# Setup-phase semaphore target in the mixer block of a Mamba / cross-attention / expert decoder layer

A Trainium2 kernel in raw Bass, reviewed for correctness before it was run.

## The reference

~~~python
import numpy as np
import jax
import jax.numpy as jnp
def _softmax(x, axis=-1):
    return jax.nn.softmax(x, axis=axis)
def _gelu(x):
    return jax.nn.gelu(x, approximate=True)
def _silu(x):
    return jax.nn.silu(x)
def _sigmoid(x):
    return jax.nn.sigmoid(x)
def _layernorm(x, axis=-1, eps=1e-05):
    m = jnp.mean(x, axis=axis, keepdims=True)
    v = jnp.var(x, axis=axis, keepdims=True)
    return (x - m) / jnp.sqrt(v + eps)
def _scatter_add(tgt, idx, src, axis=0):
    return tgt.at[idx].add(src)
def _segment_sum(src, seg, n):
    return jax.ops.segment_sum(src, seg, n)
kernel_name = 'mk_decoder_postln_d1_seqx_r4_25ef60'
def setup_inputs(seed: int=0):
    np.random.seed(seed)
    _w = jnp.asarray
    def _rec_inputs():
        import jax
        import jax.numpy as jnp
        _rk = jax.random.key(seed)
        x = -0.0002928 + 1 * jax.random.normal(jax.random.fold_in(_rk, 1), (32, 256, 256), jnp.float32)
        _lenS = 256 - jax.random.randint(jax.random.fold_in(_rk, 7), (32,), 0, max(1, 256 // 4) + 1, jnp.int32)
        _lenS2 = 256 - jax.random.randint(jax.random.fold_in(_rk, 8), (32,), 0, max(1, 256 // 4) + 1, jnp.int32)
        _ctx_1024P = jax.random.normal(jax.random.fold_in(_rk, 11), (32, 16, 256), jnp.float32)
        _ctx_1024c = jax.random.dirichlet(jax.random.fold_in(_rk, 511), 0.3 * jnp.ones((16,), jnp.float32), (32, 256))
        _ctx_1024t = jnp.einsum('bsk,bkd->bsd', _ctx_1024c, _ctx_1024P)
        _ctx_1024t = _ctx_1024t * jax.lax.rsqrt(jnp.mean(jnp.square(_ctx_1024t)) + 1e-12) * 0.953939
        ctx_1024 = -1.39393e-06 + 0.999914 * (_ctx_1024t + 0.3 * jax.random.normal(jax.random.fold_in(_rk, 611), (32, 256, 256), jnp.float32))
        return (x, ctx_1024)
    x, ctx_1024 = _rec_inputs()
    def _L0_attn_setup():
        import jax, jax.numpy as jnp
        import numpy as np
        CHUNK = 64
        key = jax.random.key(seed)
        ks = jax.random.split(key, 8)
        d_model, d_inner, n_state, dt_rank, k = (256, 512, 16, 64, 3)
        B, L = (2, 256)
        s = 0.02
        return {'x': jax.random.normal(ks[0], (B, L, d_model), jnp.float32), 'W_in': jax.random.normal(ks[1], (2 * d_inner, d_model), jnp.float32) * s, 'b_in': jnp.zeros((2 * d_inner,), jnp.float32), 'conv_w': jax.random.normal(ks[2], (d_inner, 1, k), jnp.float32) * s, 'conv_b': jnp.zeros((d_inner,), jnp.float32), 'W_x': jax.random.normal(ks[3], (dt_rank + 2 * n_state, d_inner), jnp.float32) * s, 'W_dt': jax.random.normal(ks[4], (d_inner, dt_rank), jnp.float32) * s, 'b_dt': jnp.zeros((d_inner,), jnp.float32), 'A_log': jax.random.normal(ks[5], (d_inner, n_state), jnp.float32), 'W_out': jax.random.normal(ks[6], (d_model, d_inner), jnp.float32) * s, 'b_out': jnp.zeros((d_model,), jnp.float32)}
    _L0_attn_all = _L0_attn_setup()
    _L0_attn_in = {k: v for k, v in _L0_attn_all.items() if k in ('W_in', 'b_in', 'conv_w', 'conv_b', 'W_x', 'W_dt', 'b_dt', 'A_log', 'W_out', 'b_out')}
    del _L0_attn_all
    def _L0_xattn_setup():
        import jax, jax.numpy as jnp
        import numpy as np
        D_MODEL = 256
        N_HEADS = 16
        D_K = D_MODEL // N_HEADS
        key = jax.random.key(seed)
        ks = jax.random.split(key, 11)
        B, S = (2, 512)
        scale = 1.0 / np.sqrt(D_MODEL)
        return {'query': jax.random.normal(ks[0], (B, S, D_MODEL), jnp.float32), 'key': jax.random.normal(ks[1], (B, S, D_MODEL), jnp.float32), 'value': jax.random.normal(ks[2], (B, S, D_MODEL), jnp.float32), 'w_q': jax.random.normal(ks[3], (D_MODEL, D_MODEL), jnp.float32) * scale, 'b_q': jnp.zeros((D_MODEL,), jnp.float32), 'w_k': jax.random.normal(ks[4], (D_MODEL, D_MODEL), jnp.float32) * scale, 'b_k': jnp.zeros((D_MODEL,), jnp.float32), 'w_v': jax.random.normal(ks[5], (D_MODEL, D_MODEL), jnp.float32) * scale, 'b_v': jnp.zeros((D_MODEL,), jnp.float32), 'w_o': jax.random.normal(ks[6], (D_MODEL, D_MODEL), jnp.float32) * scale, 'b_o': jnp.zeros((D_MODEL,), jnp.float32)}
    _L0_xattn_all = _L0_xattn_setup()
    _L0_xattn_in = {k: v for k, v in _L0_xattn_all.items() if k in ('w_q', 'b_q', 'w_k', 'b_k', 'w_v', 'b_v', 'w_o', 'b_o')}
    del _L0_xattn_all
    def _L0_ffn_setup():
        import jax, jax.numpy as jnp
        import numpy as np
        D_MODEL = 256
        D_FF = 704
        N_EXPERTS = 8
        key = jax.random.key(seed)
        k_in, k1, k2, k3 = jax.random.split(key, 4)
        scale = 0.02
        inputs = jax.random.normal(k_in, (4, N_EXPERTS * 512, D_MODEL), dtype=jnp.float32)
        w1 = jax.random.normal(k1, (N_EXPERTS, D_MODEL, D_FF), dtype=jnp.float32) * scale
        w3 = jax.random.normal(k3, (N_EXPERTS, D_MODEL, D_FF), dtype=jnp.float32) * scale
        w2 = jax.random.normal(k2, (N_EXPERTS, D_FF, D_MODEL), dtype=jnp.float32) * scale
        return {'inputs': inputs, 'w1': w1, 'w3': w3, 'w2': w2}
    _L0_ffn_all = _L0_ffn_setup()
    _L0_ffn_in = {k: v for k, v in _L0_ffn_all.items() if k in ('w1', 'w3', 'w2')}
    del _L0_ffn_all
    return {'x': x, 'ctx_1024': ctx_1024, 'L0_attn_W_in': _L0_attn_in['W_in'], 'L0_attn_b_in': _L0_attn_in['b_in'], 'L0_attn_conv_w': _L0_attn_in['conv_w'], 'L0_attn_conv_b': _L0_attn_in['conv_b'], 'L0_attn_W_x': _L0_attn_in['W_x'], 'L0_attn_W_dt': _L0_attn_in['W_dt'], 'L0_attn_b_dt': _L0_attn_in['b_dt'], 'L0_attn_A_log': _L0_attn_in['A_log'], 'L0_attn_W_out': _L0_attn_in['W_out'], 'L0_attn_b_out': _L0_attn_in['b_out'], 'L0_xattn_w_q': _L0_xattn_in['w_q'], 'L0_xattn_b_q': _L0_xattn_in['b_q'], 'L0_xattn_w_k': _L0_xattn_in['w_k'], 'L0_xattn_b_k': _L0_xattn_in['b_k'], 'L0_xattn_w_v': _L0_xattn_in['w_v'], 'L0_xattn_b_v': _L0_xattn_in['b_v'], 'L0_xattn_w_o': _L0_xattn_in['w_o'], 'L0_xattn_b_o': _L0_xattn_in['b_o'], 'L0_ffn_w1': _L0_ffn_in['w1'], 'L0_ffn_w3': _L0_ffn_in['w3'], 'L0_ffn_w2': _L0_ffn_in['w2']}
def reference(x, ctx_1024, L0_attn_W_in, L0_attn_b_in, L0_attn_conv_w, L0_attn_conv_b, L0_attn_W_x, L0_attn_W_dt, L0_attn_b_dt, L0_attn_A_log, L0_attn_W_out, L0_attn_b_out, L0_xattn_w_q, L0_xattn_b_q, L0_xattn_w_k, L0_xattn_b_k, L0_xattn_w_v, L0_xattn_b_v, L0_xattn_w_o, L0_xattn_b_o, L0_ffn_w1, L0_ffn_w3, L0_ffn_w2):
    import jax
    import jax.numpy as jnp
    def _L0_attn_ref(x, W_in, b_in, conv_w, conv_b, W_x, W_dt, b_dt, A_log, W_out, b_out):
        import jax, jax.numpy as jnp
        import numpy as np
        CHUNK = 64
        Bsz, L, _ = x.shape
        d_inner, n_state = A_log.shape
        dt_rank = W_dt.shape[1]
        k = conv_w.shape[-1]
        xr = x @ W_in.T + b_in
        xc, res = jnp.split(xr, 2, axis=-1)
        h = jnp.transpose(xc, (0, 2, 1))
        h = jax.lax.conv_general_dilated(h, conv_w, window_strides=(1,), padding=[(k - 1, 0)], dimension_numbers=('NCH', 'OIH', 'NCH'), feature_group_count=d_inner)
        h = h + conv_b[None, :, None]
        u = jax.nn.silu(jnp.transpose(h, (0, 2, 1)))
        xp = u @ W_x.T
        dlt, Bm, Cm = jnp.split(xp, [dt_rank, dt_rank + n_state], axis=-1)
        delta = jax.nn.softplus(dlt @ W_dt.T + b_dt)
        A = -jnp.exp(A_log)
        dA = jnp.exp(jnp.einsum('bld,dn->bldn', delta, A))
        dBu = jnp.einsum('bld,bln,bld->bldn', delta, Bm, u)
        nc = L // CHUNK
        dA_c = dA.reshape(Bsz, nc, CHUNK, d_inner, n_state).transpose(2, 0, 1, 3, 4)
        dBu_c = dBu.reshape(Bsz, nc, CHUNK, d_inner, n_state).transpose(2, 0, 1, 3, 4)
        C_c = Cm.reshape(Bsz, nc, CHUNK, n_state).transpose(2, 0, 1, 3)
        def step(carry, inp):
            a, bu, c = inp
            carry = a * carry + bu
            y = jnp.einsum('bkdn,bkn->bkd', carry, c)
            return (carry, y)
        init = jnp.zeros((Bsz, nc, d_inner, n_state), x.dtype)
        _, ys = jax.lax.scan(step, init, (dA_c, dBu_c, C_c))
        y = ys.transpose(1, 2, 0, 3).reshape(Bsz, L, d_inner)
        y = y * jax.nn.silu(res)
        return y @ W_out.T + b_out
    def _L0_xattn_ref(query, key, value, w_q, b_q, w_k, b_k, w_v, b_v, w_o, b_o):
        import jax, jax.numpy as jnp
        import numpy as np
        D_MODEL = 256
        N_HEADS = 16
        D_K = D_MODEL // N_HEADS
        B, S, _ = query.shape
        def proj(x, w, b):
            y = jnp.einsum('bsd,ed->bse', x, w) + b
            return y.reshape(B, -1, N_HEADS, D_K).transpose(0, 2, 1, 3)
        q = proj(query, w_q, b_q)
        k = proj(key, w_k, b_k)
        v = proj(value, w_v, b_v)
        scores = jnp.einsum('bhqd,bhkd->bhqk', q, k) / np.sqrt(D_K)
        attn = jax.nn.softmax(scores, axis=-1)
        out = jnp.einsum('bhqk,bhkd->bhqd', attn, v)
        out = out.transpose(0, 2, 1, 3).reshape(B, S, D_MODEL)
        out = jnp.einsum('bsd,ed->bse', out, w_o) + b_o
        return out
    def _L0_ffn_ref(inputs, w1, w3, w2):
        import jax, jax.numpy as jnp
        import numpy as np
        D_MODEL = 256
        D_FF = 704
        N_EXPERTS = 8
        B, T, D = inputs.shape
        E = w1.shape[0]
        C = T // E
        x = inputs.reshape(B, E, C, D)
        gate = jnp.einsum('becd,edf->becf', x, w1)
        up = jnp.einsum('becd,edf->becf', x, w3)
        h = jax.nn.silu(gate) * up
        out = jnp.einsum('becf,efd->becd', h, w2)
        return out.reshape(B, T, D)
    x = _layernorm(x + _L0_attn_ref(x, L0_attn_W_in, L0_attn_b_in, L0_attn_conv_w, L0_attn_conv_b, L0_attn_W_x, L0_attn_W_dt, L0_attn_b_dt, L0_attn_A_log, L0_attn_W_out, L0_attn_b_out), axis=-1)
    x = _layernorm(x + _L0_xattn_ref(x, ctx_1024, ctx_1024, L0_xattn_w_q, L0_xattn_b_q, L0_xattn_w_k, L0_xattn_b_k, L0_xattn_w_v, L0_xattn_b_v, L0_xattn_w_o, L0_xattn_b_o), axis=-1)
    x = _layernorm(x + _L0_ffn_ref(x, L0_ffn_w1, L0_ffn_w3, L0_ffn_w2), axis=-1)
    return x
_drawn_inputs = setup_inputs
def setup_inputs(seed=0):
    import zlib
    import numpy as np
    out = dict(_drawn_inputs(seed))
    spreads = {'L0_attn_b_in': (0.0, 0.8),
     'L0_attn_conv_b': (0.0, 0.8),
     'L0_attn_b_dt': (0.0, 0.8),
     'L0_attn_b_out': (0.0, 0.1),
     'L0_xattn_b_q': (0.0, 0.405),
     'L0_xattn_b_k': (0.0, 0.8),
     'L0_xattn_b_v': (0.0, 0.1),
     'L0_xattn_b_o': (0.0, 0.1)}
    factors = {'L0_attn_W_in': 8.0,
     'L0_attn_conv_w': 8.0,
     'L0_attn_W_x': 8.0,
     'L0_attn_W_dt': 8.0,
     'L0_attn_A_log': 8.0,
     'L0_attn_W_out': 8.0}
    for name, (base, spread) in spreads.items():
        noise = np.random.default_rng([zlib.crc32(name.encode()), seed]).standard_normal(out[name].shape)
        drawn = base * np.exp(spread * noise) if base else spread * noise
        out[name] = jnp.asarray(drawn.astype(out[name].dtype))
    for name, factor in factors.items():
        out[name] = (out[name] * factor).astype(out[name].dtype)
    return out
~~~

## The kernel before

This version deadlocked:

~~~text
DeadlockException: Deadlock detected!
simulate(): machine quiescent with 5 timeline(s) still parked — deadlock:
  core 0 I-16893: parked on SemWait { wait: SyncWait { sync_type: semaphore, id: 126, ant_name: Some("dA_ready"), wait_mode: sem_ge_imm, wait_value: Some(1), wait_reg: None }, receive_overhead_ns: 11 }
  core 0 I-25336: parked on SemWait { wait: SyncWait { sync_type: semaphore, id: 101, ant_name: Some("const_set_dve"), wait_mode: sem_ge_imm, wait_value: Some(21), wait_reg: None }, receive_overhead_ns: 12 }
  core 0 I-4827: parked on SemWait { wait: SyncWait { sync_type: semaphore, id: 118, ant_name: Some("delta_ready"), wait_mode: sem_ge_imm, wait_value: Some(2), wait_reg: None }, receive_overhead_ns: 8 }
  core 0 I-70: parked on SemWait { wait: SyncWait { sync_type: semaphore, id: 101, ant_name: Some("const_set_dve"), wait_mode: sem_ge_imm, wait_value: Some(21), wait_reg: None }, receive_overhead_ns: 0 }
  core 0 I-7997: parked on SemWait { wait: SyncWait { sync_type: semaphore, id: 101, ant_name: Some("const_set_dve"), wait_mode: sem_ge_imm, wait_value: Some(21), wait_reg: None }, receive_overhead_ns: 4 }
  Core 0: ACT is stuck at I-7997 (EventSemaphore, just before kernel.py:358): const_set_dve (Sem101) is 20 and must be >= 21. Everything found on this core that adds to it has run; DVE I-16891 (TensorTensor, kernel.py:500) is the last in program order.
[cut]
~~~

Parts that the change does not touch are left out, as marked.

~~~python
from contextlib import ExitStack
import numpy as np
import concourse.bass as bass
from concourse import mybir
F32 = mybir.dt.float32
F32R = mybir.dt.float32r
ALU = mybir.AluOpType
ACT = mybir.ActivationFunctionType
AX = mybir.AxisListType
P = 128
B, L, D = 32, 256, 256
DI, NS, RANK, TAPS = 512, 16, 64, 3
CH = 64
NCH = L // CH
ND = DI // P
KD = D // P
TT = L // P
H, DK = 16, 16
HG = 4
NG = H // HG
SK = 96
E, FF = 8, 704
FT = (FF + P - 1) // P
FL = FF - (FT - 1) * P
EC = L // E
ET = B * EC
EJ = ET // P
EPS = 1e-5
CT = 32
NU = DI // CT
QS = 4
NDA = 3
NB = 3
NH = 5
NPROB = 5
BC = 2 * L
EXP_LN = "natural_log_exp_and_others"
SLOTS = 16
O_CONV = 1
O_GATE = 2
O_SILU = 8
O_XP = 9
O_DT = 10
O_SP = 11
O_REP = 14
O_SCAN = 17
O_OUT = 36
O_N1 = 38
O_K = 32
O_X1T = 40
O_Q = 43
O_V = 44
O_LD = 45
O_S = 48
O_MT = 53
O_E = 57
O_PV = 61
O_ON = 63
O_ONT = 77
O_OF = 78
O_N2 = 79
STEPS_DEEP = (O_N2 + 1) // SLOTS
class Batch:
    def __init__(self, c):
        self.c, self.par = c, c % 2
    def value(self, per_batch, more):
        return self.c * per_batch + more
    def same_parity(self, per_batch):
        return (self.c // 2 + 1) * per_batch
    def ahead(self, n):
        return Batch(min(self.c + n, B - 1))
    def back(self, n):
        return Batch(self.c - n) if self.c >= n else None
def wait_all(eng, *waits):
    for sem, per, b, more in waits:
        if b is not None:
            eng.wait_ge(sem, b.value(per, more))
class Bank:
    def __init__(self):
        self.last = None
    def wait_read(self, eng):
        if self.last:
            sem, count = self.last
            eng.wait_ge(sem, count)
    def read_by(self, sem, per_batch, batch, more):
        self.last = (sem, batch.value(per_batch, more))
def run_steps(pieces, count, deep):
    by_slot = [[(o // SLOTS, f) for o, f in pieces if o % SLOTS == s] for s in range(SLOTS)]
    for t in range(count + deep):
        for slot in by_slot:
            for steps_back, piece in slot:
                if 0 <= t - steps_back < count:
                    piece(Batch(t - steps_back))
def of_batch(dram, b):
    return dram[b.c]
def mixers(nc, io, x2_dram, scratch):
    q_dram, k_dram, m_dram, d_dram, w_dram, bc_dram, x1_dram = scratch
    with ExitStack() as ctx:
        def sb(name, shape, dt=F32):
            return ctx.enter_context(nc.sbuf_tensor(name, shape, dt))
        def sem(name):
            return ctx.enter_context(nc.semaphore(name))
        w_gate = sb("w_gate", [P, KD, DI])
        w_conv = sb("w_conv", [P, TAPS, KD, DI])
        w_x = sb("w_x", [P, ND, RANK + 2 * NS])
        w_dt = sb("w_dt", [RANK + 2 * NS + 1, DI])
        w_out = sb("w_out", [P, ND, D])
        w_q, w_k, w_v, w_o = (sb(n, [P, KD, D]) for n in ("w_q", "w_k", "w_v", "w_o"))
        a_neg = sb("a_neg", [P, NU, QS])
        b_v = sb("b_v_rows", [P, D])
        bias = sb("bias", [P, BC + L], F32R)
        ident = sb("ident", [P, P])
        sel = sb("sel", [P, CT])
        eps_pad = sb("eps_pad", [P, 2])
        eps, pad = eps_pad[:, 0:1], eps_pad[:, 1:2]
        xT = sb("xT", [P, KD, TAPS - 1 + L])
        u = sb("u", [P, ND, L])
        gate = sb("gate", [P, 2, ND, L])
        xp = sb("xp", [RANK + 2 * NS + 1, L])
        delta = sb("delta", [P, ND, L])
        delta_r = sb("delta_r", [P, NU, L])
        w_r = sb("w_r", [P, NU, L])
        bc_r = sb("bc_r", [P, 2, 2, QS, L])
        dBu = sb("dBu", [P, NB, QS, L])
        h = sb("h", [P, NH, QS, L])
        g = sb("g", [P, ND, L])
        xt = sb("x_tok", [P, TT, D])
        r2 = sb("r2", [P, TT, D])
        st = sb("st", [P, 2, TT, 6])
        mv = sb("mean_var", [P, 2, TT, 2])
        rstd = sb("rstd", [P, 2, TT])
        nrstd = sb("nrstd", [P, 2, TT])
        shift = sb("shift", [P, 2, TT])
        x1T = sb("x1T", [P, KD, L])
        ctxT = sb("ctxT", [P, KD, L])
        parts = sb("parts", [P, 2, KD, L], F32R)
        v = sb("v", [P, 2, TT, H, 2 * DK])
        q_st = sb("q_st", [SK, H, L], F32R)
        k_st = sb("k_st", [SK, H, L], F32R)
        mx = sb("mx", [P, H, TT])
        m_rows = sb("m_rows", [HG * TT, 2, 2, P], F32R)
        probs = sb("probs", [P, NPROB, TT, L])
        oT = sb("oT", [P, 2, L])
        rsum = sb("rsum", [P, TT, HG])
        on = sb("on", [P, TT, D])
        onT = x1T
        def bank(name, shape):
            return ctx.enter_context(nc.psum_tensor(name, shape, F32))
        dA = [bank(f"dA_ps{i}", [P, 2, NCH, CH]) for i in range(NDA)]
        y_ps = bank("y_ps", [P, L])
        a_ps = bank("a_ps", [P, 2, L])
        f_ps = bank("f_ps", [P, 2, L])
        s_ps = bank("s_ps", [P, TT, L])
        st_ps = bank("st_ps", [P, TT, L])
        s_const = sem("const_loaded")
        s_const_v = sem("const_set_dve")
        s_const_a = sem("const_set_act")
        s_xT, s_ctxT, s_xtok = sem("xT_loaded"), sem("ctxT_loaded"), sem("x_tok_loaded")
        s_conv_mm, s_conv = sem("conv_done"), sem("conv_evacuated")
        s_gate_mm, s_gate = sem("gate_done"), sem("gate_evacuated")
        s_gsilu, s_u = sem("gate_silu_done"), sem("u_ready")
        s_xp_mm, s_xp = sem("x_proj_done"), sem("x_proj_evacuated")
        s_bc_st = sem("bc_in_dram")
        s_bc = [sem(f"bc_replicated_{i}") for i in range(2)]
        s_dt_mm, s_delta, s_w = sem("dt_proj_done"), sem("delta_ready"), sem("w_ready")
        s_d_st, s_w_st = sem("delta_in_dram"), sem("w_in_dram")
        s_rep = [sem(f"delta_w_replicated_{i}") for i in range(NU // 4)]
        s_dA, s_dBu = sem("dA_ready"), sem("dBu_ready")
        s_scan, s_hC = sem("scan_done"), sem("hC_done")
        s_sum = sem("states_summed")
        s_g = sem("gated")
        s_out_mm = sem("out_proj_done")
        s_r1, s_st1, s_mv1, s_ln1 = sem("residual1"), sem("stats1"), sem("moments1"), sem("ln1_steps")
        s_x1 = sem("x1_ready")
        s_x1_st, s_x1_ld = sem("x1_in_dram"), sem("x1_loaded")
        s_x1T_mm, s_x1T = sem("x1T_transposed"), sem("x1T_ready")
        s_q_mm, s_q_hi, s_q_lo = sem("q_done"), sem("q_high"), sem("q_low")
        s_k_mm, s_k_hi, s_k_lo = sem("k_done"), sem("k_high"), sem("k_low")
        s_v_mm, s_v = sem("v_done"), sem("v_ready")
        s_q_dram, s_k_dram = sem("q_in_dram"), sem("k_in_dram")
        s_stack = [sem(f"stack_loaded_{gr}") for gr in range(NG)]
        s_s_mm, s_max = sem("scores_done"), sem("max_done")
        s_mT_mm, s_m_hi, s_m_lo = sem("max_transposed"), sem("max_high"), sem("max_low")
        s_m_dram, s_m_row = sem("max_in_dram"), sem("max_rows_loaded")
        s_st_mm, s_exp = sem("scoresT_done"), sem("probs_ready")
        s_pv, s_oT = sem("pv_done"), sem("oT_evacuated")
        s_on_mm, s_rsum, s_on = sem("heads_transposed"), sem("rsum_ready"), sem("heads_normalised")
        s_onT_mm, s_onT = sem("onT_transposed"), sem("onT_ready")
        s_of_mm = sem("attn_out_done")
        s_r2, s_st2, s_mv2, s_ln2 = sem("residual2"), sem("stats2"), sem("moments2"), sem("ln2_steps")
        s_x2 = sem("x2_ready")
        s_x2_st = sem("x2_stored")
        w_xc, conv_rows = h[:, 0], dBu[:].rearrange("p a q t -> p (a q t)")[:, 0:TAPS * DI]
        odd = h[:, 3, 0, 0:1]
        rows, row_scales = (h[:, i].rearrange("p q t -> p (q t)")[:, 0:BC + L] for i in (1, 2))
        consts = [
            (w_gate[:], "w_gate"), (w_x[:], "w_x"), (w_dt[:], "w_dt"), (w_out[:], "w_out"), (w_q[:], "w_q"),
            (w_k[:], "w_k"), (w_v[:], "w_v"), (w_o[:], "w_o"), (a_neg[:], "a_log"), (ident[:], "ident"),
            (sel[:], "sel"), (odd, "odd"), (rows, "rows"), (row_scales, "row_scales"),
            (w_xc.rearrange("p q t -> p (q t)"), "w_xc"),
        ]
        N_CONST = len(consts) + 2
        N_SET = 9 + NDA + 3 + TAPS * KD
        STACK_DMAS = 9
        X2_DMAS = P // EC
        block = ctx.enter_context(nc.Block())
        @block.sync
        def _(sp):
            for tile, name in consts:
                sp.dma_start(tile, io[name]).then_inc(s_const, 16)
            sp.dma_start(b_v[:], io["b_v"].partition_broadcast(P)).then_inc(s_const, 16)
            sp.dma_start(conv_rows, io["conv_rows"].partition_broadcast(P)).then_inc(s_const, 16)
            sp.wait_ge(s_const_v, N_SET)
            def load_x(b):
                src = of_batch(io["xT"], b)
                wait_all(sp, (s_conv_mm, ND, b.back(1), ND), (s_gate_mm, ND, b.back(1), ND))
                sp.dma_start(xT[:, :, TAPS - 1:], src).then_inc(s_xT, 16)
            def bc_store(b):
                wait_all(sp, (s_xp, 1, b, 1), (s_bc[b.par], 32, b.back(2), 64 - 32 * b.par))
                sp.dma_start(bc_dram[b.par], xp[RANK:RANK + 2 * NS]).then_inc(s_bc_st, 16)
            def bc_load(b):
                wait_all(sp, (s_bc_st, 16, b, 16), (s_hC, NU, b.back(2), NU))
                rows = bc_dram[b.par].rearrange("(j a q) t -> j (a q t)", j=4, a=2)
                for j in range(4):
                    dst = bc_r[CT * j:CT * (j + 1), b.par].rearrange("p a q t -> p (a q t)")
                    sp.dma_start(dst, rows[j].partition_broadcast(CT)).then_inc(s_bc[b.par], 16)
            def delta_store(b):
                wait_all(sp, (s_delta, 2, b, 2), *[(s, 128, b.back(2), 128) for s in s_rep])
                sp.dma_start(d_dram[b.par], delta[:].rearrange("p k t -> p (k t)")).then_inc(s_d_st, 16)
            def w_store(b):
                wait_all(sp, (s_w, 1, b, 1), *[(s, 128, b.back(2), 128) for s in s_rep])
                sp.dma_start(w_dram[b.par], u[:].rearrange("p k t -> p (k t)")).then_inc(s_w_st, 16)
            def replicate(part):
                def piece(b):
                    tiles = slice(4 * part, 4 * (part + 1))
                    cols = slice(4 * L * part, 4 * L * (part + 1))
                    wait_all(sp, (s_d_st, 16, b, 16), (s_w_st, 16, b, 16),
                             (s_dA, 2 * NU, b.back(1), 8 * (part + 1)),
                             (s_dBu, NU, b.back(1), 4 * (part + 1)))
                    for tile, dram in ((delta_r, d_dram), (w_r, w_dram)):
                        src = dram[b.par].rearrange("(i s) c -> i (s c)", s=4)[:, cols]
                        for j in range(4):
                            dst = tile[CT * j:CT * (j + 1), tiles].rearrange("p g t -> p (g t)")
                            sp.dma_start(dst, src).then_inc(s_rep[part], 16)
                return piece
            def load_x_tok(b):
                src = of_batch(io["x_tok"], b)
                wait_all(sp, (s_x1T_mm, 1, b.back(1), 1), (s_x1_st, 16, b.back(1), 16))
                sp.dma_start(xt[:], src).then_inc(s_xtok, 16)
            def store_x1(b):
                dst = of_batch(x1_dram, b)
                wait_all(sp, (s_x1, TT, b, TT))
                sp.dma_start(dst, xt[:]).then_inc(s_x1_st, 16)
            def load_x1(b):
                src = of_batch(x1_dram, b)
                wait_all(sp, (s_x1_st, 16, b, 16), (s_x2_st, 16 * X2_DMAS, b.back(1), 16 * X2_DMAS))
                sp.dma_start(r2[:], src).then_inc(s_x1_ld, 16)
            def load_ctx(b):
                src = of_batch(io["ctxT"], b)
                wait_all(sp, (s_k_mm, KD, b.back(1), KD), (s_v_mm, TT, b.back(1), TT))
                sp.dma_start(ctxT[:], src).then_inc(s_ctxT, 16)
            def store_parts(dram, hi, lo, done):
                def piece(b):
                    wait_all(sp, (hi, 1, b, 1), (lo, 1, b, 1),
                             *[(s, STACK_DMAS * 16, b.back(2), STACK_DMAS * 16) for s in s_stack])
                    dst = dram[b.par].rearrange("c (m p) t -> p c m t", p=P)
                    sp.dma_start(dst, parts[:].bitcast(F32)).then_inc(done, 16)
                return piece
            def load_stack(gr):
                def piece(b):
                    heads = slice(HG * gr, HG * gr + HG)
                    wait_all(sp, (s_q_dram, 16, b, 16), (s_k_dram, 16, b, 16),
                             (s_st_mm, H, b.back(1), HG * gr + HG))
                    for row in range(4):
                        rows = slice(DK * row, DK * row + DK)
                        for stack, dram, part in ((q_st, q_dram, row // 2), (k_st, k_dram, row % 2)):
                            src = dram[b.par, part].rearrange("(h i) t -> i h t", i=DK)[:, heads, :]
                            sp.dma_start(stack[rows, heads, :].bitcast(F32), src).then_inc(s_stack[gr], 16)
                    sp.dma_start(q_st[4 * DK:4 * DK + 2, heads, :].bitcast(F32),
                                 k_st[4 * DK + 2:4 * DK + 4, heads, :].bitcast(F32)).then_inc(s_stack[gr], 16)
                return piece
            def store_x2(b):
                rows = x2_dram.rearrange("(a e n r) d -> n e r a d", a=TT, e=P // EC, r=EC)
                rows = rows[bass.ds(b.c, 1)].rearrange("n e r a d -> (n e) r a d")
                wait_all(sp, (s_x2, TT, b, TT))
                for q in range(X2_DMAS):
                    sp.dma_start(rows[q], r2[EC * q:EC * (q + 1)]).then_inc(s_x2_st, 16)
            run_steps([
                (0, load_x),
                (O_XP + 1, bc_store),
                (O_SP + 1, delta_store),
                (O_XP + 3, bc_load),
                (O_SP + 2, w_store),
                *[(O_REP + 4 * part, replicate(part)) for part in range(NU // 4)],
                (O_K - 2, load_ctx),
                (O_OUT - 3, load_x_tok),
                (O_K + 2, store_parts(k_dram, s_k_hi, s_k_lo, s_k_dram)),
                (O_N1 + 1, store_x1),
                (O_Q + 1, store_parts(q_dram, s_q_hi, s_q_lo, s_q_dram)),
                *[(O_LD + HG * gr, load_stack(gr)) for gr in range(NG)],
                (O_OF - 4, load_x1),
                (O_N2 + 1, store_x2),
            ], B, STEPS_DEEP)
            sp.wait_ge(s_x2_st, 16 * B * X2_DMAS)
            sp.wait_ge(s_q_dram, 16 * B)
            sp.wait_ge(s_k_dram, 16 * B)
            sp.wait_ge(s_m_dram, 16 * B * NG)
            sp.wait_ge(s_x1_st, 16 * B)
            sp.wait_ge(s_d_st, 16 * B)
            sp.wait_ge(s_w_st, 16 * B)
            sp.wait_ge(s_bc_st, 16 * B)
        @block.gpsimd
        def _(pool):
            pool.wait_ge(s_const, 16 * N_CONST)
            def w_piece(b):
                pool.wait_ge(s_delta, b.value(2, 2))
                pool.wait_ge(s_xp_mm, b.value(1, 1))
                pool.tensor_tensor(u[:], u[:], delta[:], ALU.mult).then_inc(s_w, 1)
            def dBu_piece(t):
                def piece(b):
                    n = b.value(NU, t)
                    pool.wait_ge(s_rep[t // 4], b.value(128, 128))
                    pool.wait_ge(s_bc[b.par], b.same_parity(64))
                    if n >= NB:
                        pool.wait_ge(s_scan, 2 * (n - NB) + 2)
                    pool.tensor_tensor(dBu[:, n % NB], w_r[:, t].unsqueeze(1).to_broadcast([P, QS, L]),
                                       bc_r[:, b.par, 0], ALU.mult).then_inc(s_dBu, 1)
                return piece
            def hC_piece(t):
                def piece(b):
                    n = b.value(NU, t)
                    pool.wait_ge(s_scan, 2 * n + 2)
                    pool.tensor_tensor(h[:, n % NH], h[:, n % NH], bc_r[:, b.par, 1], ALU.mult).then_inc(s_hC, 1)
                return piece
            run_steps([
                (O_SP + 1, w_piece),
                *[(O_SCAN + t - 1, dBu_piece(t)) for t in range(NU)],
                *[(O_SCAN + t + 1, hC_piece(t)) for t in range(NU)],
            ], B, STEPS_DEEP)
        @block.scalar
        def _(act):
            act.wait_ge(s_const, 16 * N_CONST)
            nc.scalar.preload_act_table_set(EXP_LN)
            nc.scalar.activation(a_neg[:], a_neg[:], ACT.Exp).then_inc(s_const_a, 1)
            act.wait_ge(s_const_v, N_SET)
            def conv_evac(half):
                def piece(b):
                    act.wait_ge(s_conv_mm, b.value(ND, 2 * half + 2))
                    if b.back(1):
                        act.wait_ge(s_w_st, b.back(1).value(16, 16))
                    nc.scalar.activation(u[:, 2 * half:2 * half + 2], a_ps[:], ACT.Copy).then_inc(s_conv, 1)
                return piece
            def gate_evac(half):
                def piece(b):
                    act.wait_ge(s_gate_mm, b.value(ND, 2 * half + 2))
                    if b.back(2):
                        act.wait_ge(s_g, b.back(2).value(ND, 2 * half + 2))
                    nc.scalar.activation(gate[:, b.par, 2 * half:2 * half + 2], f_ps[:], ACT.Copy).then_inc(s_gate, 1)
                return piece
            def silu(b):
                act.wait_ge(s_conv, b.value(2, 2))
                nc.scalar.activation(u[:], u[:], ACT.Silu).then_inc(s_u, 1)
                act.wait_ge(s_gate, b.value(2, 2))
                nc.scalar.activation(gate[:, b.par], gate[:, b.par], ACT.Silu).then_inc(s_gsilu, 1)
                nc.scalar.preload_act_table_set(EXP_LN)
            def xp_evac(b):
                act.wait_ge(s_xp_mm, b.value(1, 1))
                if b.back(1):
                    act.wait_ge(s_dt_mm, b.back(1).value(ND, ND))
                    act.wait_ge(s_bc_st, b.back(1).value(16, 16))
                nc.scalar.activation(xp[0:RANK + 2 * NS], a_ps[0:RANK + 2 * NS, 0, :], ACT.Copy).then_inc(s_xp, 1)
            def softplus(b):
                if b.back(1):
                    act.wait_ge(s_w, b.back(1).value(1, 1))
                    act.wait_ge(s_d_st, b.back(1).value(16, 16))
                for half, ps in enumerate((a_ps, f_ps)):
                    act.wait_ge(s_dt_mm, b.value(ND, 2 * half + 2))
                    nc.scalar.activation(delta[:, 2 * half:2 * half + 2], ps[:], ACT.Softplus).then_inc(s_delta, 1)
                nc.scalar.preload_act_table_set(EXP_LN)
            def decay(t, half):
                def piece(b):
                    n = b.value(2 * NU, 2 * t + half)
                    act.wait_ge(s_rep[t // 4], b.value(128, 128))
                    if n >= NDA:
                        act.wait_ge(s_scan, n - NDA + 1)
                    for q in range(2):
                        last = nc.scalar.activation(
                            dA[n % NDA][:, q, :, 1:],
                            delta_r[:, t].rearrange("p (c t) -> p c t", t=CH)[:, :, 1:],
                            ACT.Exp, scale=a_neg[:, t, 2 * half + q:2 * half + q + 1])
                    last.then_inc(s_dA, 1)
                return piece
            def norm(i, r, s_mv, s_steps, s_x):
                def piece(b):
                    act.wait_ge(s_mv, b.value(TT, TT))
                    nc.scalar.activation(rstd[:, i], mv[:, i, :, 1], ACT.Ln, bias=eps).then_inc(s_steps, 1)
                    act.wait_ge(s_steps, b.value(5, 1))
                    nc.scalar.activation(rstd[:, i], rstd[:, i], ACT.Exp, scale=-0.5).then_inc(s_steps, 1)
                    act.wait_ge(s_steps, b.value(5, 2))
                    nc.scalar.activation(nrstd[:, i], rstd[:, i], ACT.Copy, scale=-1.0).then_inc(s_steps, 1)
                    act.wait_ge(s_steps, b.value(5, 3))
                    for tt in range(TT):
                        nc.scalar.activation(shift[:, i, tt:tt + 1], mv[:, i, tt, 0:1], ACT.Identity,
# ... lines 404 to 477 left out
        def _(dve):
            nc.vector.memset(eps, EPS).then_inc(s_const_v, 1)
            nc.vector.memset(xT[:, :, 0:TAPS - 1], 0.0).then_inc(s_const_v, 1)
            for i in range(NDA):
                nc.vector.memset(dA[i][:], 0.0).then_inc(s_const_v, 1)
            nc.vector.memset(v[:], 1.0).then_inc(s_const_v, 1)
# ... lines 484 to 487 left out
            nc.vector.tensor_scalar(a_neg[:], a_neg[:], -1.0, None, ALU.mult).then_inc(s_const_v, 1)
            dve.wait_ge(s_const_v, 6 + NDA)
            nc.vector.memset(k_st[4 * DK:4 * DK + 2].bitcast(F32), 1.0).then_inc(s_const_v, 1)
            dve.wait_ge(s_const, 16 * N_CONST)
            nc.vector.tensor_tensor(rows, rows, row_scales, ALU.mult).then_inc(s_const_v, 1)
            dve.wait_ge(s_const_v, 9 + NDA)
            nc.vector.tensor_copy(bias[:], rows).then_inc(s_const_v, 1)
            dve.wait_ge(s_const_v, 10 + NDA)
            nc.vector.scalar_tensor_tensor(out=bias[:, 0:BC], in0=bias[:, 0:BC].bitcast(F32), scalar=odd,
                                           in1=rows[:, 0:BC], op0=ALU.mult, op1=ALU.add).then_inc(s_const_v, 1)
            for tap in range(TAPS):
                for k in range(KD):
                    nc.vector.tensor_tensor(w_conv[:, tap, k], w_xc[:, 2 * k:2 * k + 2].rearrange("p q t -> p (q t)"),
                                            conv_rows[:, tap * DI:(tap + 1) * DI], ALU.mult).then_inc(s_const_v, 1)
            def scan(t, half):
                def piece(b):
# ... lines 504 to 508 left out
                    nc.vector.tensor_tensor_scan(
                        h[:, n % NH, 2 * half:2 * half + 2].rearrange("p q t -> p (q t)"),
                        dA[(2 * n + half) % NDA][:].rearrange("p q c t -> p (q c t)"),
                        dBu[:, n % NB, 2 * half:2 * half + 2].rearrange("p q t -> p (q t)"),
                        0.0, ALU.mult, ALU.add).then_inc(s_scan, 1)
# ... lines 514 to 605 left out
        def _(pe):
            pe.wait_ge(s_const, 16 * N_CONST)
            pe.wait_ge(s_const_a, 1)
            pe.wait_ge(s_const_v, N_SET)
            bank_a, bank_f, bank_s = Bank(), Bank(), Bank()
            def mm(out, lhsT, rhs, first, last):
                return nc.tensor.matmul(out, lhsT, rhs, start=first, stop=last)
            def conv(m):
                def piece(b):
# ... lines 615 to 618 left out
                    mm(out, bias[0:8, m * P:(m + 1) * P], bias[0:8, BC:], True, False)
                    for tap in range(TAPS):
                        for k in range(KD):
                            i = mm(out, w_conv[:, tap, k, m * P:(m + 1) * P], xT[:, k, tap:tap + L], False,
                                   tap == TAPS - 1 and k == KD - 1)
                    i.then_inc(s_conv_mm, 1)
                    bank_a.read_by(s_conv, 2, b, m // 2 + 1)
                return piece
            def gate_proj(m):
                def piece(b):
# ... lines 629 to 633 left out
                    for k in range(KD):
                        i = mm(out, w_gate[:, k, m * P:(m + 1) * P], xT[:, k, TAPS - 1:], False, k == KD - 1)
                    i.then_inc(s_gate_mm, 1)
                    bank_f.read_by(s_gate, 2, b, m // 2 + 1)
# ... lines 638 to 801 left out
def experts(nc, io, x2_dram, out):
    with ExitStack() as ctx:
        def sb(name, shape, dt=F32):
            return ctx.enter_context(nc.sbuf_tensor(name, shape, dt))
        def sem(name):
            return ctx.enter_context(nc.semaphore(name))
        HALF = ET // 2
# ... lines 809 to 819 left out
        def bank(name):
            return ctx.enter_context(nc.psum_tensor(name, [P, HALF], F32))
# ... lines 822 to 830 left out
        OUTS = P // EC
# ... lines 832 to 976 left out
def decoder_layer(nc, io, out):
    x2_dram = nc.dram_tensor("x2_rows", (E * ET, D), F32, kind="Internal").ap()
    q_dram = nc.dram_tensor("q_parts_dram", (2, 2, D, L), F32, kind="Internal").ap()
    k_dram = nc.dram_tensor("k_parts_dram", (2, 2, D, L), F32, kind="Internal").ap()
    m_dram = nc.dram_tensor("max_rows_dram", (NG, 2, HG * L), F32, kind="Internal").ap()
    d_dram = nc.dram_tensor("delta_dram", (2, P, ND * L), F32, kind="Internal").ap()
    w_dram = nc.dram_tensor("w_dram", (2, P, ND * L), F32, kind="Internal").ap()
    bc_dram = nc.dram_tensor("bc_dram", (2, 2 * NS, L), F32, kind="Internal").ap()
    x1_dram = nc.dram_tensor("x1_dram", (B, P, TT, D), F32, kind="Internal").ap()
    mixers(nc, io, x2_dram, (q_dram, k_dram, m_dram, d_dram, w_dram, bc_dram, x1_dram))
    experts(nc, io, x2_dram, out)
def layouts(inputs):
# ... lines 989 to 998 left out
    xp_rows = np.concatenate([np.arange(RANK)] + [
        RANK + NS * c + QS * j + np.arange(QS) for j in range(NS // QS) for c in range(2)])
    lead = np.arange(L) >= TAPS - 1 - np.arange(TAPS)[:, None]
    conv_w, b_in = i["attn_conv_w"][spread, 0], i["attn_b_in"]
    rows, row_scales = np.zeros((P, 2 * L + L), np.float32), np.ones((P, 2 * L + L), np.float32)
    rows[0:2 * TAPS, 0:DI] = np.repeat(conv_w.T, 2, axis=0)
    row_scales[0:2 * TAPS, 0:DI] = b_in[spread]
    rows[0:2 * TAPS, DI:] = np.repeat(lead, 2, axis=0)
    rows[2 * TAPS:2 * TAPS + 2, 0:DI] = i["attn_conv_b"][spread]
    rows[32:34, 0:DI] = b_in[DI:]
    rows[64:66, 0:D], rows[64:66, D:2 * D] = i["xattn_b_q"], i["xattn_b_k"]
    rows[96:98, 0:D], rows[96:98, D:2 * D] = i["attn_b_out"], i["xattn_b_o"]
    for first in (2 * TAPS, 32, 64, 96):
        rows[first:first + 2, DI:] = 1.0
    return {
# ... lines 1014 to 1030 left out
        "sel": np.tile(np.eye(CT, dtype=np.float32), (P // CT, 1)),
    }
def kernel(**inputs):
# ... lines 1034 to 1037 left out
    io = {k.removeprefix("in_"): nc.dram_tensor(k, a.shape, mybir.dt.from_np(a.dtype), kind="ExternalInput").ap()
          for k, a in arrays.items()}
    out = nc.dram_tensor("out", (B, L, D), F32, kind="ExternalOutput").ap()
# ... lines 1041 to 1044 left out
~~~

## The change

The mixer block prepares its constants on the Vector engine: fills, the negated decay matrix, split-precision bias rows and convolution-folded input weights. Each step adds one to `s_const_v`. Sync, Scalar and Tensor hold their main loops until that semaphore reaches `N_SET`. The change sets `N_SET` to the number of setup instructions now issued, so that all engines start their pipelines once the constants are complete.

~~~diff
--- before.py
+++ after.py
@@ -199,9 +199,9 @@
             (sel[:], "sel"), (odd, "odd"), (rows, "rows"), (row_scales, "row_scales"),
             (w_xc.rearrange("p q t -> p (q t)"), "w_xc"),
         ]
         N_CONST = len(consts) + 2
-        N_SET = 9 + NDA + 3 + TAPS * KD
+        N_SET = 9 + NDA + 2 + TAPS * KD
         STACK_DMAS = 9
         X2_DMAS = P // EC
         block = ctx.enter_context(nc.Block())
         @block.sync
~~~

## The check

The check is the build for the chip, then a run in the instruction-level simulator with its race detector on. The run must end, and the outputs must be finite and agree with the reference within bounds. The ways it can end:

A. it passes
B. a data race: two accesses to the same memory (SBUF, PSUM or DRAM) that nothing orders, a PSUM bank conflict among them
C. a semaphore race: a wait that different increments can meet, or an increment or clear that is not ordered with a wait and can change what the wait sees
D. deadlock or hang: instructions wait on each other for ever, whether the build finds the cycle, the simulator stops, or the run times out
E. NaN or inf turns up in an output or on the way
F. wrong values: finite, but they differ from the reference by more than the check allows
G. a read of memory that was never written or still holds another tile's data, or an access out of bounds
H. the build refuses the kernel: no space, an operand or instruction that the hardware rules do not allow, or a check of the builder such as low-precision accumulation
I. the chip stops the program with an error

## The review, before the run

**Count of `s_const_v`.** The new target is `9 + NDA + 2 + TAPS * KD` = 9+3+2+6 = 20. The visible increments are:
- `eps`, `xT` pad columns, three `dA` banks and `v`: 6
- the `a_neg` negation: 1
- the `k_st` ones: 1
- `rows` times `row_scales`: 1
- the `bias` copy: 1
- the `scalar_tensor_tensor`: 1
- `w_conv`: 6

That makes 17, with a few lines left out. The earlier run stopped at exactly 20, with every increment executed and the last `w_conv` product last, so the hidden lines hold 3. A target of 20 is reachable, and only by the whole set, so no engine is released early.

**Inner waits on the Vector engine.** With 3 hidden increments:
- The count before `a_neg` is 6+NDA. `wait_ge(s_const_v, 6 + NDA)` therefore covers the hidden fills before the `k_st` ones overwrite part of them.
- The count after `rows` is 9+NDA, so the `bias` copy waits for the scaled rows.
- The count after the copy is 10+NDA, so the in-place residual step waits for the copy.

All increments come from one in-order engine, so different increments cannot satisfy one wait. The earlier run carried out this whole phase with no race reported.

**`s_const`.** There are 15 entries in `consts` plus `b_v` and `conv_rows`, which is 17 = `N_CONST`. The waits use 16*17, the full total.

**Borrowed buffers.** `w_xc`, `rows`, `row_scales` and `odd` live in `h`; `conv_rows` lives in `dBu`.
- The first scan into `h` needs `dA`, which Scalar writes only after `N_SET`.
- The first Pool write to `dBu` needs `s_rep`, fed by Sync DMAs after `N_SET`.

With the exact total, no setup read is still outstanding. Sizes fit: 768 of 1024 columns for rows, 1536 of 3072 for `conv_rows`, 1024 for `w_xc`.

**Bias numerics.** `bias*odd + rows` gives the rounded value on even rows if `odd` is 0 there, and the residual on odd rows if `odd` is -1. The host array is not visible. The `lead` mask `t >= TAPS-1-tap` matches causal padding, and eight rows (six tap rows, two `conv_b` rows) match `bias[0:8]`. All of `bias` is written.

**Main pipeline, Scalar, Vector and Pool.**
- `dA` reuse waits `s_scan >= n-NDA+1`, and column 0 of each chunk stays at the zero fill.
- `dBu` reuse waits `2*(n-NB)+2`, and `hC_piece` waits for both scan halves.

**Main pipeline, DMA.**
- `s_rep` gets 2*4*16 = 128 per batch, as waited.
- `s_bc` gets 64 per use of a parity, and `64 - 32*par` gives the right target for both parities.
- `s_stack` gets 9 DMAs, matching `STACK_DMAS`.
- `u` is not rewritten until `s_w_st` of the previous batch. `delta` waits on `s_d_st` and `s_w`.
- `s_d_st`, `s_w_st`, `s_bc_st` and `s_xT` each have one DMA in flight at a time, because the next producer waits for the previous completion.

**Sync queue order.** `replicate(part)` at step 14+4*part needs decays of the previous batch that fall at 4+4*part or earlier in the same frame. `load_x1` at 74 needs the previous `store_x2` at 64. `load_ctx` at 30 needs the previous `O_V` at 28. No cycle appears.

**PSUM.** The eight declared banks fill the space, and the earlier run got past the build. The two `a_ps` halves are finished groups before they are read, so a later `start` in the same bank clears bits but not data, as the Trainium skill's page on PSUM states.

**Least trust.** The least certain place is the unseen body that the deadlock kept from running, above all the sign of `odd`, the host layouts and the expert phase. Nothing visible there conflicts with the new total.

Chances: A 0.75, B 0.05, C 0.02, D 0.05, E 0.01, F 0.08, G 0.02, H 0.01, I 0.01.

Forecast: A

## The result

The version passed the check. It also gave the right result on a Trainium2 chip.

## Why

**The start-up target.** `N_SET = 9 + NDA + 2 + TAPS * KD` is 9 + 3 + 2 + 6 = 20. The earlier run decides this number. It reports that `const_set_dve` "is 20 and must be >= 21" and that "Everything found on this core that adds to it has run". So the setup phase makes exactly 20 increments, and a target of 20 needs all of them.

**The earlier deadlock in code order.** On the Vector engine the setup steps come first, and the scans, which need `dA_ready`, come after them. On Scalar, `act.wait_ge(s_const_v, N_SET)` comes before every decay that raises `dA_ready`. Vector had finished its setup and was parked at `dA_ready`, while Scalar was parked at 21. No instruction was left to make the 21st increment. Pool, parked on `delta_ready`, depended on Scalar's softplus, which also stands behind that wait. Lowering the target by one removes the wait that nothing could meet.

**What one too low would do.** A target of 19 would release Tensor with one setup step possibly unfinished. The last step is the final `w_conv` product, and `conv` reads all six slices. Nothing in the lines printed would order that read after the write. This variant was not run.

**Order inside the setup.** Counting 3 increments in the lines left out, 9 steps come before the `a_neg` negation. The negation makes 10, the `k_st` fill 11 and the `rows` product 12. `dve.wait_ge(s_const_v, 9 + NDA)` is 12, so the `bias` copy follows the product. `10 + NDA` is 13, so the in-place residual follows the copy. The 3 is itself the run's total of 20 less the 17 increments printed, and the inner waits fit it.

**Borrowed buffers.** `w_xc`, `rows`, `row_scales` and `odd` lie in `h`, and `conv_rows` lies in `dBu`. Pool does not wait on `N_SET`. It is held by `pool.wait_ge(s_delta, b.value(2, 2))` and later by `s_rep`, and both depend on engines that waited for 20. The first write to `dBu` therefore follows the last setup read.

**Reuse in the loop.**
- `dA` has three banks. Half-tile `n` overwrites what half-tile `n - 3` read, and that scan is increment `n - 2`. The line `act.wait_ge(s_scan, n - NDA + 1)` asks for exactly that. One less would let Scalar write a bank that Vector may still read.
- `dBu` has three slots. Tile `n - 3` ends with increment `2 * (n - NB) + 2`, the value awaited.
- `s_rep[part]` gets 2 × 4 DMAs of 16, which is 128 per batch, as waited.
- `s_bc` gets 64 for each batch of a parity. When the batch two back, for which `bc_store` waits, is 0, 1 or 2, its formula gives 64, 64 or 128, which agrees with `same_parity(64)` of that batch.

**What the evidence does not settle.** The pass covers the whole program, the parts left out included, but it names no single ordering. It does not show how near the values come to the bounds. The content of `odd`, the rest of the host layouts, the scan's own waits and the expert phase cannot be followed line by line, and only the passing check and the chip result vouch for them.

## On a chip

The Trainium skill's VectorE page reports stale reads measured on silicon when one Vector instruction reads what the instruction just before it wrote and no semaphore stands between them. The setup code puts waits such as `dve.wait_ge(s_const_v, 9 + NDA)` between its dependent steps where they are printed, and the result given states that the output was right on a Trainium2 chip. One correct chip run does not rule out faults that depend on timing.

## The review in hindsight

The forecast was right. The deciding step was: "The earlier run stopped at exactly 20, with every increment executed". It took the true count from the tool message, then compared it with the new formula, and so also excluded an early release.

Two statements rest on less than they claim. "The earlier run carried out this whole phase with no race reported" is true of the text printed, but that text is a cut deadlock report. It shows that the phase ran; it does not show that the phase is free of races.

"`replicate(part)` at step 14+4*part needs decays of the previous batch that fall at 4+4*part" gives a step for the decays, but Scalar's schedule is among the lines left out. Only the Pool side can be checked: `O_SCAN + t - 1` less 16 is 3+4*part for the last tile of the part, which is before 14+4*part. The conclusion held, but the number for the decays fits `O_SCAN + t` less 16 and cannot be read from a printed line of Scalar's schedule.

## What to carry to other kernels

When a start-up semaphore target is written as a sum by hand, count the increments in code order and compare both ways: a target one too high hangs every waiter if nothing else adds to the semaphore, and a target one too low can let them start before the last step is done. A deadlock report that gives the value reached and says that every increment it found has run supplies the total that the code makes. It does not say whether the target is too high or a setup step or its increment is missing, so check that before lowering the target. After correcting the target, check that inner waits on the same semaphore still match their positions, and that engines which skip the wait are held by another one.
